# A change to a kernel

A Trainium2 kernel in raw Bass. Each change is traced through the code before it is run; then its result is given, and at the end why.

## The kernel

This version passes the check below. Parts that the changes do not touch are left out, as marked.

~~~python
from contextlib import ExitStack
import concourse.bass as bass
from concourse import mybir
F32 = mybir.dt.float32
F32R = mybir.dt.float32r
ALU = mybir.AluOpType
ACT = mybir.ActivationFunctionType
AX = mybir.AxisListType
def xattn_softmoe_kernel(
    nc: bass.Bass,
    x: bass.AP,
    ctx_1024: bass.AP,
# ... lines 13 to 21 left out
):
    B, T, D = x.shape
    M = ctx_1024.shape[1]
    INNER = Wq.shape[1]
    DH = 64
    HEADS = INNER // DH
    ROWS = HEADS * T
    NT = ROWS // 128
    NC = 12
    CK = M // NC
    KB = 3
# ... lines 33 to 35 left out
    PT = 2 * T
# ... lines 37 to 39 left out
    N_EXP, _, H = expert_w.shape
    SLOTS = phi_w.shape[0]
    P_SLOT = SLOTS // N_EXP
    NS = SLOTS // 128
    EPT = 128 // P_SLOT
    NQ = TOK // PT
    LC = SLOTS // 512
    BW = 256
    BR = SLOTS // BW
    assert ROWS == NT * 128 and NT == 7 and M == NC * CK and KW <= 512 and D == 128
    GROUPS = ((0, 2), (2, 5), (5, 7))
    NG = len(GROUPS)
    NP = 5
    PLACES = ((0, 1, 2, 3, 4, 0, 1), (3, 4, 0, 1, 2, 3, 4))
    def wait(eng, sem, value):
        if isinstance(value, int) and value <= 0:
            return
        eng.wait_ge(sem, value)
    with ExitStack() as ctx:
        def sem(name):
            return ctx.enter_context(nc.semaphore(name))
        def sb(name, shape, dt=F32):
            return ctx.enter_context(nc.sbuf_tensor(name, shape, dt))
        scores = ctx.enter_context(nc.psum_tensor("scores", [128, KB, 512], F32))
        turned = ctx.enter_context(nc.psum_tensor("turned", [128, 2, 512], F32))
        acc = ctx.enter_context(nc.psum_tensor("acc", [128, 512], F32))
        misc = ctx.enter_context(nc.psum_tensor("misc", [128, 2, 512], F32))
        ident = sb("ident", [128, 128])
        zero = sb("zero", [128, 1])
        neghalf = sb("neghalf", [128, NQ])
        x_sb = sb("x_sb", [PT, NQ, D])
        b_hl = sb("b_hl", [128, BW], F32R)
        pick = sb("pick", [128, BR], F32R)
# ... lines 73 to 79 stand in the diff
        lnrs = sb("lnrs", [PT, NQ])
        place = [(nc.sbuf_base + 63) // 64 * 64]
        def at(name, shape, dt, address):
            return nc.alloc_sbuf_tensor_at(name, shape, dt, offset=address)
        def nbytes(shape):
            n = 4
            for d in shape[1:]:
                n *= d
            return n
        def take(name, shape, dt=F32):
            address = place[0]
            place[0] += (nbytes(shape) + 31) // 32 * 32
            return at(name, shape, dt, address), address
        pT_h, pT_h_at = take("pT_h", [128, NP, NC, 128], F32R)
        pT_l, pT_l_at = take("pT_l", [128, NP, NC, 128], F32R)
        TILE = nbytes([1, NC, 128])
        prob0, prob_at = take("prob0", [128, M])
        prob = [prob0, take("prob1", [128, M])[0]]
        ctx_nh0, n0_at = take("ctx_nh0", [CK, NC, D], F32R)
        ctx_nl0, _ = take("ctx_nl0", [CK, NC, D], F32R)
        ctx_nh1, n1_at = take("ctx_nh1", [CK, NC, D], F32R)
        ctx_nl1, _ = take("ctx_nl1", [CK, NC, D], F32R)
        ctx_th1, t1_at = take("ctx_th1", [D, M], F32R)
        ctx_tl1, _ = take("ctx_tl1", [D, M], F32R)
        qk_h1, _ = take("qk_h1", [D, HEADS, T], F32R)
        qk_l1, _ = take("qk_l1", [D, HEADS, T], F32R)
# ... lines 106 to 117 stand in the diff
        rbc, rbc_at = take("rbc", [128, 384])
        small, _ = take("small", [128, 36])
        bankmax = small[:, 0:2 * KB].rearrange("p (u k) -> p u k", u=2)
        negmax, den, rden = small[:, 6:8], small[:, 8:22], small[:, 22:36]
        half_stat, _ = take("half_stat", [PT, P_SLOT])
# ... lines 123 to 129 stand in the diff
        KB4 = 4096
        wq_sb = at("wq_sb", [D, INNER], F32, pT_h_at)
        wk_sb = at("wk_sb", [D, INNER], F32, pT_h_at + KB4)
        wqT = at("wqT", [128, HEADS // 2, D], F32, pT_h_at + 2 * KB4)
        wkT = at("wkT", [128, HEADS // 2, D], F32, pT_h_at + 3 * KB4)
        xn = at("xn", [PT, NQ, D], F32, pT_h_at + 4 * KB4)
# ... lines 136 to 159 stand in the diff
        xt_var = at("xt_var", [128, NS], F32, rbc_at + 512)
        xt_rs = at("xt_rs", [128, NS], F32, rbc_at + 576)
        xt_nb = at("xt_nb", [128, NS], F32, rbc_at + 640)
# ... lines 163 to 174 left out
        setup_act = sem("setup_act")
        setup_dve = sem("setup_dve")
        ctx0_in = [sem(f"ctx0_in{k}") for k in range(KB)]
# ... lines 178 to 180 left out
        ctxT_pe = sem("ctxT_pe")
        ctxT_hi = sem("ctxT_hi")
        ctxT_lo = sem("ctxT_lo")
# ... lines 184 to 189 stand in the diff
        bmax_dve = sem("bmax_dve")
        negmax_dve = sem("negmax_dve")
        exp_act = sem("exp_act")
        turned_pe = sem("turned_pe")
        pT_hi = sem("pT_hi")
        pT_lo = sem("pT_lo")
        pv_pe = sem("pv_pe")
# ... lines 197 to 205 left out
        phi_in = sem("phi_in")
        ew_in = sem("ew_in")
        eb_in = sem("eb_in")
# ... lines 209 to 213 left out
        phi_cp = sem("phi_cp")
# ... lines 215 to 218 left out
        x2nT_act = sem("x2nT_act")
# ... lines 220 to 263 left out
        S0, S1, S2, T0, T1, ACC, M0, M1 = range(8)
# ... lines 265 to 272 left out
        def rounds_of_qk(t):
            return min(4, -(-(-(-128 * (t + 1) // T)) // 4))
# ... lines 275 to 281 left out
        def _(sp):
            sp.dma_start(x_sb[:, :, :], x_v).then_inc(x_in, 16)
            for k in range(KB):
                chunks = slice(CPB * k, CPB * k + CPB)
                sp.dma_start(ctx_raw[:, chunks, :], ctx_v[0][:, chunks, :]).then_inc(ctx0_in[k], 16)
            sp.dma_start(wv_sb[:, :], Wv).then_inc(wvo_in, 16)
            sp.dma_start(wo_sb[:, :, :], Wo.rearrange("(j p) n -> p j n", p=128)).then_inc(wvo_in, 16)
            def load_ctx(b):
                sp.wait_ge(ctxT_pe, KB * b)
                sp.wait_ge(ctx_nat, b)
                sp.dma_start(ctx_raw[:, :, :], ctx_v[b]).then_inc(ctx_in, 16)
            def spread_rden(n, a, grp):
# ... lines 294 to 296 left out
                sp.wait_ge(rden_dve, n)
                sp.dma_start(row.rearrange("(r t) -> r t", t=w), rden[:, a * NT + t0:a * NT + t1]).then_inc(rden_out, 16)
                sp.wait_ge(rden_out, 16 * n)
                wait(sp, oT_dve, n - 1)
                sp.dma_start(rbc[:, 0:128 * w], row.partition_broadcast(128)).then_inc(rbc_in, 16)
            load_ctx(1)
# ... lines 303 to 309 stand in the diff
                spread_rden(NG * b + 1, b % 2, 0)
# ... lines 311 to 317 stand in the diff
                             eb_v[n].partition_broadcast(P_SLOT)).then_inc(eb_in, 16)
            sp.wait_ge(pv_pe, NG * B)
            sp.dma_start(ew[:, :, :], expert_w.rearrange("n d h -> d n h")).then_inc(ew_in, 16)
            for part, (q0, q1) in enumerate(PARTS):
                sp.wait_ge(out_dve, part + 1)
                sp.dma_start(out_v[:, q0:q1, :], out_sb[:, q0:q1, :]).then_inc(stored, 16)
            sp.wait_ge(stored, 16 * len(PARTS))
        @block.gpsimd
        def _(pool):
            gp = nc.gpsimd
            gp.memset(ident[:, :], 0.0).then_inc(zeroed, 1)
            gp.memset(zero[:, :], 0.0).then_inc(zeroed, 1)
            gp.memset(neghalf[:, :], -0.5).then_inc(zeroed, 1)
            pool.wait_ge(zeroed, 3)
            gp.affine_select(out=ident[:, :], in_=ident[:, :], compare_op=ALU.not_equal,
# ... lines 333 to 335 left out
            gp.tensor_tensor(pick[:, :], ident[:, 0:BR], ident[:, 32:32 + BR], ALU.add).then_inc(pick_ready, 1)
            def split_ctx(b, a, first=False):
                if first:
                    for k in range(KB):
# ... lines 340 to 342 left out
                wait(pool, pv_pe, NG * (b - 1))
                gp.tensor_tensor(ctx_nh[a][:, :, :].rearrange("p j d -> p (j d)"),
                                 ctx_raw[:, :, :].rearrange("p j d -> p (j d)"),
                                 zero[0:CK, :].broadcast_to([CK, NC * D]), ALU.add).then_inc(nat_hi, 1)
# ... lines 347 to 361 stand in the diff
                                 ALU.pow).then_inc(ln_rs, 1)
            def by_expert(ap):
# ... lines 364 to 369 stand in the diff
            def dispatch_scale(q):
                pool.wait_ge(drec_dve, q + 1)
                gp.tensor_tensor(by_expert(disp[q]), by_expert(disp[q]),
                                 dsum[q][:, :].unsqueeze(2).broadcast_to([PT, N_EXP, P_SLOT]),
                                 ALU.mult).then_inc(disp_pool, 1)
            def combine_scale(q, end=SLOTS):
                pool.wait_ge(crec_dve, q + 1)
                part = comb[q][:, 0:end].rearrange("p (n s) -> p n s", s=P_SLOT)
                gp.tensor_tensor(part, part,
                                 csum[q][:, :].unsqueeze(1).broadcast_to([PT, end // P_SLOT, P_SLOT]),
                                 ALU.mult).then_inc(comb_pool, 1)
            def combine_shift(q, n0=0, n1=N_EXP):
                pool.wait_ge(cmax_dve, q + 1)
                if q == LAST:
                    pool.wait_ge(last_dsub, LC)
                gp.tensor_tensor(by_expert(comb[q])[:, n0:n1, :], by_expert(logit[q])[:, n0:n1, :],
                                 cmax[q][:, :].unsqueeze(1).broadcast_to([PT, n1 - n0, P_SLOT]),
                                 ALU.subtract).then_inc(csub_pool, 1)
            def last_scale(c):
                e0, e1 = EPB * c, EPB * c + EPB
                pool.wait_ge(last_drec, c + 1)
                gp.tensor_tensor(by_expert(disp[LAST])[:, e0:e1, :], by_expert(disp[LAST])[:, e0:e1, :],
                                 dsum[LAST][:, e0:e1].unsqueeze(2).broadcast_to([PT, EPB, P_SLOT]),
                                 ALU.mult).then_inc(last_disp, 1)
            def slot_root(r):
                pool.wait_ge(mv_dve, r + 1)
                ks = slice(4 * r, 4 * r + 4)
                gp.tensor_scalar(xt_nb[:, ks], xt_mv[:, ks, 0], -1.0, None, ALU.mult)
                gp.tensor_scalar(xt_var[:, ks], xt_mv[:, ks, 1], EPS, None, ALU.add).then_inc(var_pool, 1)
                pool.wait_ge(var_pool, r + 1)
                gp.tensor_tensor(xt_rs[:, ks], xt_var[:, ks], neghalf[:, 0:4], ALU.pow).then_inc(rs_pool, 1)
                pool.wait_ge(rs_pool, r + 1)
                gp.tensor_tensor(xt_nb[:, ks], xt_nb[:, ks], xt_rs[:, ks], ALU.mult).then_inc(nb_pool, 1)
# ... lines 403 to 409 stand in the diff
                             ALU.add).then_inc(bias_hi, 1)
            pool.wait_ge(bias_hi, 1)
            gp.tensor_tensor(b_hl[32:64, :], b_raw[32:64, :], b_hl[32:64, :].bitcast(F32),
# ... lines 413 to 430 stand in the diff
            combine_shift(1)
            root(3, 2, 3)
            dispatch_scale(1)
# ... lines 434 to 452 left out
        def _(pe):
            mm = nc.tensor.matmul
            tr = nc.tensor.transpose
            def turn_ctx(b, k, m, first=False):
                if first:
                    pe.wait_ge(ctx0_in[k], 16)
                else:
                    pe.wait_ge(ctx_in, 16 * b)
# ... lines 461 to 471 stand in the diff
                    last = tr(bank(k)[:, 128 * c:128 * c + 128], w[:, 128 * j:128 * j + 128], ident[:, :])
                last.then_inc(setup_pe, 1)
            def head_products(wT, right, r, k):
                p = DH * (r % 2)
                for c in range(4):
                    j = r // 2 * 4 + c
                    last = mm(bank(k)[:, 128 * c:128 * c + 128], wT[p:p + DH, j, :],
                              right[p:p + DH, j, :], start=True, stop=True)
                last.then_inc(setup_pe, 1)
            def head_pairs(wT, right, r, k0, k1):
                for c in range(4):
                    j = r // 2 * 4 + c
                    first = mm(bank(k0)[:, 128 * c:128 * c + 128], wT[0:DH, j, :], right[0:DH, j, :],
# ... lines 485 to 487 left out
                    second = mm(bank(k1)[:, 128 * c:128 * c + 128], wT[DH:128, j, :], right[DH:128, j, :],
# ... lines 489 to 503 left out
            pe.wait_ge(setup_act, 3)
            head_pairs(wqT, wkT, 0, T1, S0)
            pe.wait_ge(ctxT_lo, 1)
            turn_ctx(0, 2, 1, first=True)
# ... lines 508 to 514 stand in the diff
                hi = qk_h[a][:, :, :].rearrange("p h t -> p (h t)")[:, rows]
                lo = qk_l[a][:, :, :].rearrange("p h t -> p (h t)")[:, rows]
                for k in range(KB):
                    o = scores[:, k, 0:KW]
                    keys = slice(KW * k, KW * k + KW)
                    mm(o, hi, ctx_th[a][:, keys], start=True, stop=False)
                    mm(o, hi, ctx_tl[a][:, keys], start=False, stop=False)
                    mm(o, lo, ctx_th[a][:, keys], start=False, stop=True).then_inc(scores_pe, 1)
            def turn_probs(g, u, k):
                m = (KB * u + k) % 2
                wait(pe, pT_lo, KB * g + k - 1)
# ... lines 526 to 531 left out
                last.then_inc(turned_pe, 1)
            def context_product(b, grp, chunks, by_bank=False):
# ... lines 534 to 538 left out
                if chunks[0] == 0:
                    if not by_bank:
                        pe.wait_ge(pT_lo, KB * (b * NT + t1))
                    pe.wait_ge(ctx_nat, b + 1)
                    wait(pe, oT_dve, NG * b + grp)
                for j in chunks:
                    if by_bank and j % CPB == 0:
                        pe.wait_ge(pT_lo, KB * (b * NT + t1 - 1) + j // CPB + 1)
# ... lines 547 to 550 left out
                if chunks[-1] == NC - 1:
                    last.then_inc(pv_pe, 1)
            def spread_last_rden():
                t0, t1 = GROUPS[2]
                for t in range(t0, t1):
                    last = tr(misc[:, 0, 128 * (t - t0):128 * (t - t0) + 128],
                              rden[:, NT + t:NT + t + 1].broadcast_to([128, 128]), ident[:, :])
                last.then_inc(rbc_pe, 1)
            def project(r):
                for h in range(8 * r, 8 * r + 8):
                    last = mm(misc[:, 1, 0:PT].rearrange("p (b t) -> p b t", b=2), wvo[:, h, :],
                              oT[:, :, h, :], start=(h == 0), stop=(h == HEADS - 1))
                return last
            def turn_phi(n, k):
                for c in range(4):
                    last = tr(bank(k)[:, 128 * c:128 * c + 128], phi_sb[:, 4 * n + c, :], ident[:, :])
                last.then_inc(phi_pe, 1)
            def turn_y(q, k):
                pe.wait_ge(y_act, q + 1)
                tr(bank(k)[0:PT, 0:D], yT[:, PT * q:PT * q + PT], ident[:, :]).then_inc(yturn_pe, 1)
# ... lines 571 to 573 left out
            def logits(q, c):
                o = bank(LOGIT_BANKS[q][c])[0:PT, :]
                mm(o, x2nT[:, PT * q:PT * q + PT], phiT[:, 512 * c:512 * c + 512], start=True, stop=False)
                for e in range(512 // BW):
                    row = 512 // BW * c + e
                    last = mm(o[:, BW * e:BW * e + BW], pick[:, row:row + 1].broadcast_to([128, PT]),
                              b_hl[:, :], start=False, stop=(e == 512 // BW - 1))
# ... lines 581 to 589 stand in the diff
                if b in (2, 4, 6) and t == 6:
                    turn_y((b - 2) // 2, M1)
                if b in (3, 5, 7) and t == 1:
                    turn_x2n((b - 3) // 2, M1)
                if b == B - 1 and t == 2:
                    pe.wait_ge(x2nT_act, 3)
                    logits(2, 0)
                if b == B - 1 and t == 3:
                    pe.wait_ge(logit_act, 2 * LC + 1)
# ... lines 599 to 624 stand in the diff
                    pe.wait_ge(phi_cp, LC)
                    pe.wait_ge(bias_lo, 1)
                    pe.wait_ge(pick_ready, 1)
                    logits(i - 1, 0)
                if b in (3, 5) and t == 5:
# ... lines 630 to 636 stand in the diff
                if b == B - 1 and t == 3:
                    pe.wait_ge(logit_act, 2 * LC + 2)
                    logits(2, 3)
# ... lines 640 to 646 stand in the diff
                if a == 0 and b > 0 and t == 5:
                    project(1).then_inc(y_pe, 1)
            def share(b, t):
# ... lines 650 to 658 left out
            def half(b, first=False):
                i, a = b // 2, b % 2
                for t in range(NT):
                    g = b * NT + t
                    before = g > 0
# ... lines 664 to 673 stand in the diff
                        turn_probs(g - 1, u, 1)
# ... lines 675 to 681 stand in the diff
                            turn_weight(wv_sb, 0, ACC)
# ... lines 683 to 694 stand in the diff
                            pe.wait_ge(qk_lo, 3)
                            head_products(wvT, wo_sb, 2, M0)
                            pe.wait_ge(qk_lo, 4)
                            turn_ctx(1, 0, 1)
                        if t == 3:
                            pe.wait_ge(setup_act, 7)
                            head_products(wvT, wo_sb, 1, ACC)
                            pe.wait_ge(setup_dve, 6)
                            turn_ctx(1, 1, 0)
                            pe.wait_ge(ctxT_lo, KB + 1)
                            head_products(wvT, wo_sb, 3, M1)
                        if t == 4:
                            pe.wait_ge(setup_dve, 7)
                            turn_ctx(1, 2, 1)
                            pe.wait_ge(setup_act, 8)
# ... lines 710 to 728 left out
            def turn_comb(q):
                pe.wait_ge(comb_pool, q + 1)
                for r in range(4):
# ... lines 732 to 735 left out
                    elif q == 2:
                        pe.wait_ge(logit_act, 3 * LC + r + 1)
# ... lines 738 to 747 left out
            pe.wait_ge(logit_act, 2 * LC + 3)
            pe.wait_ge(rden_dve, NG * B)
# ... lines 750 to 754 left out
            pe.wait_ge(logit_act, 3 * LC)
            pe.wait_ge(oT_dve, NG * B)
# ... lines 757 to 765 left out
            pe.wait_ge(x2nT_act, NQ)
# ... lines 767 to 824 left out
        def _(act):
            act.dma_start(wq_sb[:, :], Wq).then_inc(wq_in, 16)
            act.dma_start(wk_sb[:, :], Wk).then_inc(wk_in, 16)
            def copy_out(n, dst, k, scale=None):
                act.wait_ge(setup_pe, n)
                if scale:
                    return nc.scalar.mul(dst, blocks4(bank(k)), scale).then_inc(setup_act, 1)
                return nc.scalar.copy(dst, blocks4(bank(k))).then_inc(setup_act, 1)
# ... lines 833 to 845 stand in the diff
                               turned[0:CK, (KB * u + k) % 2, :].rearrange("p (c r) -> p c r", c=CPB)
                               ).then_inc(pT_hi, 1)
            def exp_tile(g, u, a, t):
                act.wait_ge(negmax_dve, g + 1)
                nc.scalar.activation(prob[u][:, :].rearrange("p (k w) -> p k w", k=KB), scores[:, :, 0:KW],
                                     ACT.Exp, bias=negmax[:, u:u + 1],
                                     accum_out=den[:, a * NT + t:a * NT + t + 1]).then_inc(exp_act, 1)
            def copy_y(q):
                act.wait_ge(y_pe, q + 1)
                nc.scalar.copy(yT[:, PT * q:PT * q + PT], misc[:, 1, 0:PT]).then_inc(y_act, 1)
            def copy_last_rbc():
                act.wait_ge(rbc_pe, 1)
                act.wait_ge(oT_dve, NG * B - 1)
                nc.scalar.copy(rbc[:, 0:256], misc[:, 0, 0:256]).then_inc(rbc_act, 1)
            def copy_phi(n, k):
                act.wait_ge(phi_pe, n + 1)
                nc.scalar.copy(phiT[:, 512 * n:512 * n + 512], bank(k)).then_inc(phi_cp, 1)
            def copy_x2nT(q, k):
                act.wait_ge(x2nT_pe, q + 1)
                nc.scalar.copy(x2nT[:, PT * q:PT * q + PT], bank(k)[:, 0:PT]).then_inc(x2nT_act, 1)
            def copy_logits(q, c):
                act.wait_ge(logit_pe, LC * q + c + 1)
                if q == LAST:
                    act.wait_ge(last_dsub, c + 1)
                nc.scalar.copy(logit[q][:, 512 * c:512 * c + 512],
                               bank(LOGIT_BANKS[q][c])[0:PT, :]).then_inc(logit_act, 1)
            def copy_combT(q):
                for r in range(4):
                    act.wait_ge(combT_pe, 4 * q + r + 1)
                    nc.scalar.copy(combT[:, 4 * r:4 * r + 4, PT * q:PT * q + PT],
                                   blocks4(bank(RING[r]), PT)).then_inc(combT_act, 1)
            def dispatch_exp(q):
                act.wait_ge(dsub_pool, q + 1)
                nc.scalar.activation(disp[q][:, :], disp[q][:, :], ACT.Exp).then_inc(dexp_act, 1)
            def last_dispatch_exp(c):
                cols = slice(512 * c, 512 * c + 512)
                act.wait_ge(last_dsub, c + 1)
                nc.scalar.activation(disp[LAST][:, cols], disp[LAST][:, cols], ACT.Exp).then_inc(last_dexp, 1)
            def combine_exp(q):
                act.wait_ge(csub_pool, NQ + 1 if q == LAST else q + 1)
# ... lines 886 to 893 stand in the diff
                    combine_exp((b - 5) // 2)
                if b in (3, 5, 7) and t == 1:
                    copy_x2nT((b - 3) // 2, M1)
                if b == B - 1 and t == 2:
                    copy_logits(2, 0)
                if b == B - 1 and t == 3:
# ... lines 900 to 911 stand in the diff
                    copy_logits(2, 1)
                if b == B - 1 and t == 3:
# ... lines 914 to 920 left out
            def half(b, first=False):
                i, a = b // 2, b % 2
                for t in range(NT):
                    g = b * NT + t
                    u = g % 2
                    before = g > 0
                    if before:
                        hi_probs(g - 1, 1 - u, (t - 1) % NT, 0)
                    exp_tile(g, u, a, t)
                    mid_step(b, t)
                    if before:
                        hi_probs(g - 1, 1 - u, (t - 1) % NT, 1)
                        hi_probs(g - 1, 1 - u, (t - 1) % NT, 2)
# ... lines 934 to 942 stand in the diff
                        if t == 3:
                            copy_out(14, wvo[:, 1:8:2, :], ACC)
# ... lines 945 to 951 left out
            copy_out(3, wkT[:, 0:4, :], S2)
            hi_ctx(0, 0, 0, 1)
# ... lines 954 to 961 stand in the diff
            G = B * NT
            hi_probs(G - 1, 1, NT - 1, 0)
            hi_probs(G - 1, 1, NT - 1, 1)
            copy_last_rbc()
            hi_probs(G - 1, 1, NT - 1, 2)
# ... lines 967 to 970 left out
            copy_x2nT(LAST, M0)
# ... lines 972 to 985 left out
            def copy_xtT(r):
                act.wait_ge(xtT_pe, r + 1)
                nc.scalar.copy(xtT[:, 4 * r:4 * r + 4, :], blocks4(bank(RING[r]))).then_inc(xtT_act, 1)
# ... lines 989 to 999 left out
        def _(dve):
# ... lines 1001 to 1011 left out
            def layernorm_apply(n, src, dst, q0, q1, done):
                dve.wait_ge(ln_rs, n + 1)
                for q in range(q0, q1):
                    s = v.tensor_scalar(dst[:, q, :], src[:, q, :], lnmv[:, q, 0:1], lnrs[:, q:q + 1],
                                        ALU.subtract, ALU.mult)
# ... lines 1017 to 1020 left out
            def copy_out(n, dst, k, scale=None):
                dve.wait_ge(setup_pe, n)
                if scale:
                    return v.tensor_scalar(dst, blocks4(bank(k)), scale, None, ALU.mult).then_inc(setup_dve, 1)
                return v.tensor_copy(dst, blocks4(bank(k))).then_inc(setup_dve, 1)
            def lo_ctx(b, a, k, m):
                dve.wait_ge(ctxT_hi, KB * b + (k + 1))
# ... lines 1028 to 1035 stand in the diff
                                ALU.subtract).then_inc(qk_lo, 1)
            def row_max(g, u):
                for k in range(KB):
                    dve.wait_ge(scores_pe, KB * g + (k + 1))
# ... lines 1040 to 1044 left out
            def lo_probs(g, u, t, k):
                dve.wait_ge(pT_hi, KB * g + (k + 1))
                dst = slice(CPB * k, CPB * k + CPB)
                place = PLACES[g // NT % 2][t]
                v.tensor_tensor(pT_l[0:CK, place, dst, :],
                                turned[0:CK, (KB * u + k) % 2, :].rearrange("p (c r) -> p c r", c=CPB),
                                pT_h[0:CK, place, dst, :].bitcast(F32), ALU.subtract).then_inc(pT_lo, 1)
            def invert(b, grp):
                t0, t1 = GROUPS[grp]
                tiles = slice(b % 2 * NT + t0, b % 2 * NT + t1)
                dve.wait_ge(exp_act, b * NT + t1)
                v.reciprocal(rden[:, tiles], den[:, tiles]).then_inc(rden_dve, 1)
            def normalise(b, grp):
                a, n = b % 2, NG * b + grp + 1
# ... lines 1059 to 1066 left out
                dve.wait_ge(pv_pe, n)
                if a == 0 and grp == 0:
                    wait(dve, y_pe, b // 2)
# ... lines 1070 to 1072 left out
            def residual(q):
                dve.wait_ge(yturn_pe, q + 1)
                v.tensor_tensor(x_sb[:, q, :], x_sb[:, q, :], misc[0:PT, 1, 0:D], ALU.add).then_inc(x1_dve, 1)
# ... lines 1076 to 1081 left out
            def dispatch_max(q, part):
                dve.wait_ge(logit_act, LC * q + 2 * part + 2)
# ... lines 1084 to 1086 left out
            def combine_max_part(q, part):
                dve.wait_ge(logit_act, LC * (q + 1))
# ... lines 1089 to 1094 left out
            def combine_max(q):
                dve.wait_ge(logit_act, LC * (q + 1))
                v.tensor_reduce(cmax[q][:, :], by_slot(logit[q][:, :]), AX.X, ALU.max).then_inc(cmax_dve, 1)
            def dispatch_sum(q, part):
                dve.wait_ge(dexp_act, q + 1)
                half_n = slice(N_EXP // 2 * part, N_EXP // 2 * part + N_EXP // 2)
                v.tensor_reduce(dsum[q][:, half_n], by_expert(disp[q][:, :])[:, half_n, :], AX.X,
                                ALU.add).then_inc(dsum_dve, 1)
# ... lines 1103 to 1105 left out
            def combine_sum_part(q, part):
                dve.wait_ge(cexp_act, q + 1)
                dst = half_stat if part else csum[q]
                v.tensor_reduce(dst[:, :], by_slot(comb[q][:, HALF * part:HALF * part + HALF]), AX.X,
                                ALU.add).then_inc(csum_part, 1)
                if part:
                    dve.wait_ge(csum_part, 6 if q == LAST else 2 * (q + 1))
                    v.tensor_tensor(csum[q][:, :], csum[q][:, :], half_stat[:, :], ALU.add).then_inc(csum_dve, 1)
                    dve.wait_ge(csum_dve, q + 1)
                    v.reciprocal(csum[q][:, :], csum[q][:, :]).then_inc(crec_dve, 1)
            def combine_sum(q):
                dve.wait_ge(cexp_act, q + 1)
                v.tensor_reduce(csum[q][:, :], by_slot(comb[q][:, :]), AX.X, ALU.add).then_inc(csum_dve, 1)
# ... lines 1119 to 1124 left out
            def last_shift(c):
                lg, dp, mx, _ = last_part(c)
                dve.wait_ge(logit_pe, LC * LAST + c + 1)
                v.tensor_reduce(mx, lg, AX.X, ALU.max).then_inc(last_dmax, 1)
                dve.wait_ge(last_dmax, c + 1)
                v.tensor_tensor(dp, lg, mx.unsqueeze(2).broadcast_to([PT, EPB, P_SLOT]),
                                ALU.subtract).then_inc(last_dsub, 1)
            def last_sum(c):
                _, dp, _, sm = last_part(c)
                dve.wait_ge(last_dexp, c + 1)
                v.tensor_reduce(sm, dp, AX.X, ALU.add).then_inc(last_dsum, 1)
# ... lines 1136 to 1162 left out
            def half(b, first=False):
                i, a = b // 2, b % 2
                for t in range(NT):
                    g = b * NT + t
# ... lines 1167 to 1174 left out
                    if g > 0:
                        lo_probs(g - 1, 1 - u, (t - 1) % NT, 0)
                    if t == 0 and not first:
                        invert(b - 1, 2)
                    if t == 2:
                        invert(b, 0)
                    if t == 5:
# ... lines 1182 to 1201 stand in the diff
                        if t == 3:
                            lo_ctx(1, 1, 1, 0)
                            copy_out(15, wvo[:, 9:16:2, :], M1)
# ... lines 1205 to 1207 left out
            lo_ctx(0, 0, 0, 1)
            dve.wait_ge(setup_pe, 5)
            v.tensor_copy(xnT[:, :], bank(ACC)[:, 0:TOK]).then_inc(setup_dve, 1)
# ... lines 1211 to 1217 stand in the diff
            invert(B - 1, 2)
            normalise(B - 1, 1)
            lo_probs(G - 1, 1, NT - 1, 0)
            lo_probs(G - 1, 1, NT - 1, 1)
            lo_probs(G - 1, 1, NT - 1, 2)
# ... lines 1223 to 1241 left out
            def add_expert_bias(r):
                dve.wait_ge(yt_pe, r + 1)
                v.tensor_tensor(yt[:, 4 * r:4 * r + 4, :], blocks4(bank(SLOT_BANKS[r])),
                                eb[:, 4 * r:4 * r + 4, :], ALU.add).then_inc(yt_dve, 1)
# ... lines 1246 to 1271 left out
            for part, (q0, q1) in enumerate(PARTS):
                dve.wait_ge(y2_pe, part + 1)
                v.tensor_tensor(out_sb[:, q0:q1, :], x_sb[:, q0:q1, :],
                                bank(SLOT_BANKS[part])[0:PT, 0:D * (q1 - q0)].rearrange("p (q d) -> p q d", d=D),
                                ALU.add).then_inc(out_dve, 1)
# ... lines 1277 to 1297 left out
~~~

## The check

Each version is built for the chip and then run in the instruction-level simulator with its race detector on. The run must end, and the outputs must be finite and agree with the reference within bounds. A version can fail by a data race, a semaphore race, a deadlock, NaN or inf, wrong values, a read of memory that it has not written, or a refusal by the build. The simulator fills memory that was never written with NaN and refuses most reads of bytes that still belong to an earlier tile.

## Change 1, to the kernel above

~~~diff
--- before.py
+++ after.py
@@ -73,7 +73,6 @@
         x2n = sb("x2n", [PT, NQ, D])
         xnT = sb("xnT", [D, TOK])
         x2nT = yT = xnT
-        phiT = sb("phiT", [D, SLOTS])
         lnbuf = sb("lnbuf", [PT, NQ, 6])
         lnmv = sb("lnmv", [PT, NQ, 2])
         lnvar = sb("lnvar", [PT, NQ])
@@ -106,12 +105,13 @@
         ctx_th0, t0_at = take("ctx_th0", [D, M], F32R)
         ctx_tl0, _ = take("ctx_tl0", [D, M], F32R)
         qk_h0, _ = take("qk_h0", [D, HEADS, T], F32R)
+        wqk, wqk_at = take("wqk", [D, HEADS, D])
         qk_l0, _ = take("qk_l0", [D, HEADS, T], F32R)
+        qk_raw, qk_raw_at = take("qk_raw", [D, HEADS, T])
+        logit1, logit1_at = take("logit1", [PT, SLOTS])
         ctx_raw, raw_at = take("ctx_raw", [CK, NC, D])
-        qk_raw, _ = take("qk_raw", [D, HEADS, T])
         ctx_nh, ctx_nl, ctx_th, ctx_tl = [ctx_nh0, ctx_nh1], [ctx_nl0, ctx_nl1], [ctx_th0, ctx_th1], [ctx_tl0, ctx_tl1]
         qk_h, qk_l = [qk_h0, qk_h1], [qk_l0, qk_l1]
-        wqk, wqk_at = take("wqk", [D, HEADS, D])
         wvo, _ = take("wvo", [D, HEADS, D])
         oT, oT_at = take("oT", [D, 2, HEADS, T])
         oT_cols = oT[:, :, :, :].rearrange("p b h t -> p b (h t)")
@@ -123,7 +123,7 @@
         rden_row = nc.dram_tensor("rden_row", [NG, 128, 3], F32, kind="Internal").ap()
         logit0, phi_at = take("logit0", [PT, SLOTS])
         disp0, disp0_at = take("disp0", [PT, SLOTS])
-        logit1, _ = take("logit1", [PT, SLOTS])
+        phiT, phiT_at = take("phiT", [D, SLOTS])
         _, stat0_at = take("stat0", [PT, 96])
         _, stat1_at = take("stat1", [PT, 96])
         assert place[0] <= nc.sbuf_usable_end
@@ -136,24 +136,33 @@
         wv_sb = at("wv_sb", [D, INNER], F32, pT_h_at + 3 * TILE)
         wo_sb = at("wo_sb", [128, HEADS // 2, D], F32, pT_h_at + 3 * TILE + KB4)
         wvT = at("wvT", [128, HEADS // 2, D], F32, pT_h_at + 3 * TILE + 2 * KB4)
+        AHEAD = (6, 7, 2, 3, 4, 5)
+        QKB = nbytes([1, HEADS, T])
+        NA = T * len(AHEAD)
+        ahead = at("ahead", [D, len(AHEAD), HEADS, T], F32, qk_raw_at - 3 * QKB)
+        assert qk_raw_at - 3 * QKB >= wqk_at
+        wqk_h = at("wqk_h", [D, HEADS, D], F32R, phi_at)
+        wqk_l = at("wqk_l", [D, HEADS, D], F32R, disp0_at)
+        xa_h = at("xa_h", [D, NA], F32R, phiT_at)
+        xa_l = at("xa_l", [D, NA], F32R, phiT_at + 4 * NA)
         KB8 = 8192
         phi_sb = at("phi_sb", [128, NS, D], F32, phi_at)
-        b_raw = at("b_raw", [128, BW], F32, disp0_at)
+        b_raw = at("b_raw", [128, BW], F32, logit1_at + 2 * QKB)
         logit = [logit0, logit1, at("logit2", [PT, SLOTS], F32, t0_at), at("logit3", [PT, SLOTS], F32, t1_at + KB8)]
-        disp = [disp0, at("disp1", [PT, SLOTS], F32, wqk_at), at("disp2", [PT, SLOTS], F32, t0_at + KB8),
+        disp = [disp0, at("disp1", [PT, SLOTS], F32, wqk_at), at("disp2", [PT, SLOTS], F32, n0_at),
                 at("disp3", [PT, SLOTS], F32, t1_at)]
         comb = logit
-        stats_at = [stat0_at, stat1_at, t0_at + 2 * KB8, t0_at + 2 * KB8 + 384]
+        stats_at = [stat0_at, stat1_at, t0_at + KB8, t0_at + KB8 + 384]
         dmax = [at(f"dmax{q}", [PT, N_EXP], F32, stats_at[q]) for q in range(NQ)]
         dsum = dmax
         cmax = [at(f"cmax{q}", [PT, P_SLOT], F32, stats_at[q] + 256) for q in range(NQ)]
         csum = cmax
         combT = at("combT", [128, NS, TOK], F32, pT_h_at)
         ew = at("ew", [D, N_EXP, H], F32, pT_l_at)
-        eb = at("eb", [128, NS, H], F32, n0_at)
+        eb = at("eb", [128, NS, H], F32, prob_at + 2048)
         xt = at("xt", [128, NS, D], F32, disp0_at)
         xtT = at("xtT", [128, NS, 128], F32, wqk_at)
-        yt = at("yt", [128, NS, H], F32, raw_at)
+        yt = at("yt", [128, NS, H], F32, t0_at)
         out_sb = at("out_sb", [PT, NQ, D], F32, oT_at + 2048)
         xt_st = at("xt_st", [128, NS, 6], F32, rbc_at)
         xt_mv = at("xt_mv", [128, NS, 2], F32, rbc_at + 384)
@@ -184,6 +193,12 @@
         qk_pe = sem("qk_pe")
         qk_hi = sem("qk_hi")
         qk_lo = sem("qk_lo")
+        wqk_hi = sem("wqk_hi")
+        wqk_lo = sem("wqk_lo")
+        xa_hi = sem("xa_hi")
+        xa_lo = sem("xa_lo")
+        ahead_pe = sem("ahead_pe")
+        ahead_act = sem("ahead_act")
         qkb_hi = sem("qkb_hi")
         qkb_lo = sem("qkb_lo")
         scores_pe = sem("scores_pe")
@@ -303,7 +318,6 @@
             sp.wait_ge(bias_zero, 1)
             for p in (0, 32):
                 sp.dma_start(b_raw[p:p + BR, :], phi_b.rearrange("(c e) -> c e", c=BR)).then_inc(bias_in, 16)
-            sp.dma_start(phi_sb[:, :, :], phi_w.rearrange("(k p) d -> p k d", p=128)).then_inc(phi_in, 16)
             for b in range(B):
                 if b > 0:
                     spread_rden(NG * b, (b + 1) % 2, 2)
@@ -311,7 +325,10 @@
                 if b + 2 < B:
                     load_ctx(b + 2)
                 spread_rden(NG * b + 2, b % 2, 1)
-            sp.wait_ge(pv_pe, NG * (B - 1))
+                if b == 1:
+                    sp.wait_ge(ahead_pe, HEADS)
+                    sp.dma_start(phi_sb[:, :, :], phi_w.rearrange("(k p) d -> p k d", p=128)).then_inc(phi_in, 16)
+            sp.wait_ge(turned_pe, KB * B * NT)
             eb_v = expert_b.rearrange("(k n) h -> n k h", n=EPT)
             for n in range(EPT):
                 sp.dma_start(eb[n * P_SLOT:(n + 1) * P_SLOT, :, :],
@@ -347,15 +364,35 @@
                 pool.wait_ge(nat_hi, b + 1)
                 gp.tensor_tensor(ctx_nl[a][:, :, :], ctx_raw[:, :, :],
                                  ctx_nh[a][:, :, :].bitcast(F32), ALU.subtract).then_inc(ctx_nat, 1)
-            def split_qk(i):
-                pool.wait_ge(qk_lo, 4 * (i + 1))
-                wait(pool, scores_pe, KB * 2 * NT * i)
-                gp.tensor_tensor(qk_h[1][:, :, :].rearrange("p h t -> p (h t)"),
-                                 qk_raw[:, :, :].rearrange("p h t -> p (h t)"),
-                                 zero[:, :].broadcast_to([D, ROWS]), ALU.add).then_inc(qkb_hi, 1)
-                pool.wait_ge(qkb_hi, i + 1)
-                gp.tensor_tensor(qk_l[1][:, :, :], qk_raw[:, :, :],
-                                 qk_h[1][:, :, :].bitcast(F32), ALU.subtract).then_inc(qkb_lo, 1)
+            def split_qk(b):
+                a = b % 2
+                if b == 1:
+                    pool.wait_ge(qk_lo, 4)
+                    raw = qk_raw[:, :, :]
+                else:
+                    pool.wait_ge(ahead_act, HEADS)
+                    pool.wait_ge(scores_pe, KB * NT * (b - 1))
+                    raw = ahead[:, AHEAD.index(b), :, :]
+                gp.tensor_tensor(qk_h[a][:, :, :], raw, zero[:, :].unsqueeze(2).broadcast_to([D, HEADS, T]),
+                                 ALU.add).then_inc(qkb_hi, 1)
+                pool.wait_ge(qkb_hi, b)
+                gp.tensor_tensor(qk_l[a][:, :, :], raw, qk_h[a][:, :, :].bitcast(F32),
+                                 ALU.subtract).then_inc(qkb_lo, 1)
+            def split_weights():
+                pool.wait_ge(setup_act, 5)
+                pool.wait_ge(setup_dve, 4)
+                gp.tensor_tensor(wqk_h[:, :, :], wqk[:, :, :], zero[:, :].unsqueeze(2).broadcast_to([D, HEADS, D]),
+                                 ALU.add).then_inc(wqk_hi, 1)
+                gp.tensor_tensor(xa_h[:, 0:PT], xnT[:, 3 * PT:4 * PT], zero[:, :].broadcast_to([D, PT]), ALU.add)
+                gp.tensor_tensor(xa_h[:, PT:NA], xnT[:, PT:3 * PT], zero[:, :].broadcast_to([D, 2 * PT]),
+                                 ALU.add).then_inc(xa_hi, 1)
+                pool.wait_ge(wqk_hi, 1)
+                gp.tensor_tensor(wqk_l[:, :, :], wqk[:, :, :], wqk_h[:, :, :].bitcast(F32),
+                                 ALU.subtract).then_inc(wqk_lo, 1)
+                pool.wait_ge(xa_hi, 1)
+                gp.tensor_tensor(xa_l[:, 0:PT], xnT[:, 3 * PT:4 * PT], xa_h[:, 0:PT].bitcast(F32), ALU.subtract)
+                gp.tensor_tensor(xa_l[:, PT:NA], xnT[:, PT:3 * PT], xa_h[:, PT:NA].bitcast(F32),
+                                 ALU.subtract).then_inc(xa_lo, 1)
             def root(n, q0, q1):
                 pool.wait_ge(ln_var, n + 1)
                 gp.tensor_tensor(lnrs[:, q0:q1], lnvar[:, q0:q1], neghalf[0:PT, q0:q1],
@@ -364,6 +401,8 @@
                 return ap[:, :].rearrange("p (n s) -> p n s", n=N_EXP)
             def dispatch_shift(q):
                 pool.wait_ge(dmax_dve, 2 * (q + 1))
+                if q == 1:
+                    pool.wait_ge(qkb_lo, B - 1)
                 gp.tensor_tensor(by_expert(disp[q]), by_expert(logit[q]),
                                  dmax[q][:, :].unsqueeze(2).broadcast_to([PT, N_EXP, P_SLOT]),
                                  ALU.subtract).then_inc(dsub_pool, 1)
@@ -403,7 +442,8 @@
             gp.memset(b_raw[:, :], 0.0).then_inc(bias_zero, 1)
             root(0, 0, NQ)
             split_ctx(0, 0, first=True)
-            split_qk(0)
+            split_qk(1)
+            split_weights()
             split_ctx(1, 1)
             pool.wait_ge(bias_in, 32)
             gp.tensor_tensor(b_hl[:, :], b_raw[:, :], zero[:, :].broadcast_to([128, BW]),
@@ -413,18 +453,21 @@
                              ALU.subtract).then_inc(bias_lo, 1)
             pool.wait_ge(bias_lo, 1)
             split_ctx(2, 0)
-            split_qk(1)
+            split_qk(2)
+            split_qk(3)
             split_ctx(3, 1)
             root(1, 0, 1)
+            split_qk(4)
             split_ctx(4, 0)
-            split_qk(2)
+            split_qk(5)
             dispatch_shift(0)
             split_ctx(5, 1)
             combine_shift(0)
             root(2, 1, 2)
+            split_qk(6)
             split_ctx(6, 0)
             dispatch_scale(0)
-            split_qk(3)
+            split_qk(7)
             combine_scale(0)
             dispatch_shift(1)
             split_ctx(7, 1)
@@ -461,11 +504,16 @@
                 for c in range(CPB):
                     last = tr(misc[:, m, CK * c:CK * c + CK], ctx_raw[:, CPB * k + c, :], ident[0:CK, 0:CK])
                 last.then_inc(ctxT_pe, 1)
-            def make_qk(i, r, m):
+            def make_qk(r, m):
                 for c in range(4):
                     last = mm(misc[:, m, PT * c:PT * c + PT], wqk[:, 4 * r + c, :],
-                              xnT[:, bass.ds(i * PT, PT)], start=True, stop=True)
+                              xnT[:, 0:PT], start=True, stop=True)
                 last.then_inc(qk_pe, 1)
+            def ahead_head(h, m):
+                o = misc[:, m, 0:NA]
+                mm(o, wqk_h[:, h, :], xa_h[:, :], start=True, stop=False)
+                mm(o, wqk_h[:, h, :], xa_l[:, :], start=False, stop=False)
+                mm(o, wqk_l[:, h, :], xa_h[:, :], start=False, stop=True).then_inc(ahead_pe, 1)
             def turn_weight(w, half, k):
                 for c in range(4):
                     j = 4 * half + c
@@ -508,7 +556,7 @@
             pe.wait_ge(setup_act, 4)
             pe.wait_ge(setup_dve, 3)
             pe.wait_ge(ctxT_lo, 2)
-            make_qk(0, 0, 0)
+            make_qk(0, 0)
             def make_scores(g, a, t):
                 wait(pe, exp_act, g)
                 rows = slice(128 * t, 128 * t + 128)
@@ -581,9 +629,17 @@
                 last.then_inc(logit_pe, 1)
             def mid_step(b, t):
                 q = (b - 4) // 2
-                if b == 2 and t == 0:
-                    pe.wait_ge(phi_in, 16)
-                    turn_phi(0, M0)
+                if b == 1 and t == 0:
+                    pe.wait_ge(wqk_lo, 1)
+                    pe.wait_ge(xa_lo, 1)
+                    ahead_head(0, 0)
+                    ahead_head(1, 1)
+                if b == 1 and 1 <= t <= 5:
+                    pe.wait_ge(ahead_act, 2 * t + 2)
+                    ahead_head(2 * t + 2, 1)
+                if b == 1 and t == 5:
+                    pe.wait_ge(ctxT_lo, KB * (b + 2))
+                    ahead_head(13, 0)
                 if b in (4, 6) and t == 0:
                     pe.wait_ge(logit_act, LC * q + 2)
                     logits(q, 3)
@@ -599,26 +655,43 @@
                     logits(2, 2)
             def end_step(b, t):
                 i, a, q = b // 2, b % 2, (b - 4) // 2
+                if b == 1 and t == 0:
+                    pe.wait_ge(ahead_act, 1)
+                    ahead_head(2, 0)
+                    pe.wait_ge(ahead_act, 2)
+                    ahead_head(3, 1)
                 if 1 <= t <= 3 and b < B - 1:
                     if t > 1:
                         pe.wait_ge(ctxT_lo, KB * (b + 1) + t - 1)
+                    elif b == 1:
+                        pe.wait_ge(ahead_act, 3)
                     elif b == 2:
-                        pe.wait_ge(phi_cp, 1)
+                        pe.wait_ge(ahead_act, HEADS)
+                    elif b == 3:
+                        pe.wait_ge(phi_cp, LC)
                     elif b in (4, 6):
                         pe.wait_ge(logit_act, LC * (q + 1))
                     turn_ctx(b + 1, t - 1, 0)
-                if a == 1 and 2 <= t <= 5 and b < B - 1:
-                    if t > 2:
-                        pe.wait_ge(qk_lo, 4 * (i + 1) + t - 2)
-                    else:
-                        wait(pe, x2nT_act, i)
-                    make_qk(i + 1, t - 2, 1)
-                if b == 2 and t <= 2:
-                    if t == 0:
-                        pe.wait_ge(qk_lo, 4 * (i + 1))
-                    else:
-                        pe.wait_ge(phi_cp, t + 1)
-                    turn_phi(t + 1, M1)
+                if b == 1 and 1 <= t <= 4:
+                    pe.wait_ge(ahead_act, 2 * t + 3)
+                    ahead_head(2 * t + 3, 1)
+                if b == 1 and t == 5:
+                    pe.wait_ge(ahead_act, 13)
+                    ahead_head(14, 1)
+                    pe.wait_ge(ahead_act, 14)
+                    ahead_head(15, 0)
+                if b == 2 and t == 2:
+                    pe.wait_ge(phi_in, 16)
+                    turn_phi(0, M1)
+                if b == 2 and t == 3:
+                    pe.wait_ge(phi_cp, 1)
+                    turn_phi(1, M1)
+                if b == 2 and t == 5:
+                    pe.wait_ge(ctxT_lo, KB * (b + 2))
+                    turn_phi(2, M0)
+                if b == 2 and t == 6:
+                    pe.wait_ge(phi_cp, 3)
+                    turn_phi(3, M0)
                 if b in (3, 5) and t == 4:
                     pe.wait_ge(ctxT_lo, KB * (b + 2))
                     pe.wait_ge(x2nT_act, i)
@@ -630,7 +703,6 @@
                     pe.wait_ge(logit_act, LC * (i - 1) + 1)
                     logits(i - 1, 1)
                 if b in (3, 5) and t == 6:
-                    pe.wait_ge(qk_lo, 4 * (i + 1) + 4)
                     logits(i - 1, 2)
                 if b == B - 1 and t == 2:
                     logits(2, 1)
@@ -640,7 +712,7 @@
                 if a == 0 and b > 0 and t == 4:
                     pe.wait_ge(oT_dve, NG * b)
                     if b == 2:
-                        pe.wait_ge(phi_cp, LC)
+                        pe.wait_ge(phi_cp, 2)
                     else:
                         pe.wait_ge(logit_act, LC * q + 3)
                     project(0)
@@ -664,10 +736,10 @@
                     u = (g + 1) % 2
                     if t == 0:
                         pe.wait_ge(ctxT_lo, KB * (b + 1))
-                        if a == 1:
-                            pe.wait_ge(qkb_lo, i + 1)
-                    if a == 0:
-                        pe.wait_ge(qk_lo, i * 4 + rounds_of_qk(t))
+                        if b > 0:
+                            pe.wait_ge(qkb_lo, b)
+                    if b == 0:
+                        pe.wait_ge(qk_lo, rounds_of_qk(t))
                     make_scores(g, a, t)
                     if before:
                         turn_probs(g - 1, u, 0)
@@ -675,7 +747,7 @@
                     mid_step(b, t)
                     if first:
                         if t == 0:
-                            make_qk(0, 1, 1)
+                            make_qk(1, 1)
                             pe.wait_ge(setup_dve, 1)
                             head_pairs(wqT, wkT, 2, T0, T1)
                             pe.wait_ge(wvo_in, 32)
@@ -683,12 +755,12 @@
                             pe.wait_ge(setup_act, 5)
                             pe.wait_ge(setup_dve, 4)
                             pe.wait_ge(qk_lo, 1)
-                            make_qk(0, 2, 0)
+                            make_qk(2, 0)
                         if t == 1:
                             pe.wait_ge(setup_act, 6)
                             turn_weight(wv_sb, 1, ACC)
                             pe.wait_ge(qk_lo, 2)
-                            make_qk(0, 3, 1)
+                            make_qk(3, 1)
                         if t == 2:
                             pe.wait_ge(setup_dve, 5)
                             head_products(wvT, wo_sb, 0, ACC)
@@ -833,13 +905,15 @@
             def hi_ctx(b, a, k, m):
                 act.wait_ge(ctxT_pe, KB * b + (k + 1))
                 nc.scalar.copy(ctx_th[a][:, KW * k:KW * k + KW], misc[:, m, 0:KW]).then_inc(ctxT_hi, 1)
-            def hi_qk(i, r, m):
-                act.wait_ge(qk_pe, i * 4 + (r + 1))
-                if r == 0:
-                    wait(act, qkb_lo, i)
+            def hi_qk(r, m):
+                act.wait_ge(qk_pe, r + 1)
                 both = misc[:, m, 0:4 * PT].rearrange("p (h b t) -> p b h t", h=4, b=2)
                 nc.scalar.copy(qk_raw[:, 4 * r:4 * r + 4, :], both[:, 1])
                 nc.scalar.copy(qk_h[0][:, 4 * r:4 * r + 4, :], both[:, 0]).then_inc(qk_hi, 1)
+            def copy_head(h, m):
+                act.wait_ge(ahead_pe, h + 1)
+                nc.scalar.copy(ahead[:, :, h, :],
+                               misc[:, m, 0:NA].rearrange("p (b t) -> p b t", t=T)).then_inc(ahead_act, 1)
             def hi_probs(g, u, t, k):
                 act.wait_ge(turned_pe, KB * g + (k + 1))
                 nc.scalar.copy(pT_h[0:CK, PLACES[g // NT % 2][t], CPB * k:CPB * k + CPB, :],
@@ -886,8 +960,13 @@
                 nc.scalar.activation(comb[q][:, :], comb[q][:, :], ACT.Exp).then_inc(cexp_act, 1)
             def mid_step(b, t):
                 q = (b - 4) // 2
-                if b == 2 and t == 0:
-                    copy_phi(0, M0)
+                if b == 1 and t == 0:
+                    copy_head(0, 0)
+                    copy_head(1, 1)
+                if b == 1 and 1 <= t <= 5:
+                    copy_head(2 * t + 2, 1)
+                if b == 1 and t == 5:
+                    copy_head(13, 0)
                 if b in (4, 6) and t == 0:
                     copy_logits(q, 3)
                 if b in (5, 7) and t == 0:
@@ -900,12 +979,20 @@
                     copy_logits(2, 2)
             def end_step(b, t):
                 i, a, q = b // 2, b % 2, (b - 4) // 2
+                if b == 1 and t == 0:
+                    copy_head(2, 0)
+                    copy_head(3, 1)
                 if 1 <= t <= 3 and b < B - 1:
                     hi_ctx(b + 1, 1 - a, t - 1, 0)
-                if a == 1 and 2 <= t <= 5 and b < B - 1:
-                    hi_qk(i + 1, t - 2, 1)
-                if b == 2 and t <= 2:
-                    copy_phi(t + 1, M1)
+                if b == 1 and 1 <= t <= 4:
+                    copy_head(2 * t + 3, 1)
+                if b == 1 and t == 5:
+                    copy_head(14, 1)
+                    copy_head(15, 0)
+                if b == 2 and 2 <= t <= 3:
+                    copy_phi(t - 2, M1)
+                if b == 2 and t >= 5:
+                    copy_phi(t - 3, M0)
                 if b in (3, 5) and t >= 4:
                     copy_logits(i - 1, t - 4)
                 if b == B - 1 and t == 2:
@@ -934,9 +1021,9 @@
                     if first:
                         if t == 0:
                             copy_out(10, wvT[:, 0:4, :], ACC)
-                            hi_qk(0, 2, 0)
+                            hi_qk(2, 0)
                         if t == 1:
-                            hi_qk(0, 3, 1)
+                            hi_qk(3, 1)
                         if t == 2:
                             copy_out(12, wvo[:, 0:8:2, :], ACC)
                             hi_ctx(1, 1, 0, 1)
@@ -954,8 +1041,8 @@
             hi_ctx(0, 0, 1, 0)
             copy_out(6, wqk[:, 0:8:2, :], T1, SCALE)
             hi_ctx(0, 0, 2, 1)
-            hi_qk(0, 0, 0)
-            hi_qk(0, 1, 1)
+            hi_qk(0, 0)
+            hi_qk(1, 1)
             copy_out(8, wqk[:, 8:16:2, :], T0, SCALE)
             for b in range(B):
                 half(b, first=(b == 0))
@@ -1028,8 +1115,8 @@
                 cols = slice(KW * k, KW * k + KW)
                 v.tensor_tensor(ctx_tl[a][:, cols], misc[:, m, 0:KW], ctx_th[a][:, cols].bitcast(F32),
                                 ALU.subtract).then_inc(ctxT_lo, 1)
-            def lo_qk(i, r, m):
-                dve.wait_ge(qk_hi, i * 4 + (r + 1))
+            def lo_qk(r, m):
+                dve.wait_ge(qk_hi, r + 1)
                 both = misc[:, m, 0:4 * PT].rearrange("p (h b t) -> p b h t", h=4, b=2)
                 hs = slice(4 * r, 4 * r + 4)
                 v.tensor_tensor(qk_l[0][:, hs, :], both[:, 0], qk_h[0][:, hs, :].bitcast(F32),
@@ -1182,20 +1269,18 @@
                         invert(b, 1)
                     if 2 <= t <= 4 and b < B - 1 and not first:
                         lo_ctx(b + 1, 1 - a, t - 2, 0)
-                    if a == 1 and 3 <= t <= 6 and b < B - 1:
-                        lo_qk(i + 1, t - 3, 1)
                     ffn_step(b, t)
                     if g > 0:
                         lo_probs(g - 1, 1 - u, (t - 1) % NT, 1)
                         lo_probs(g - 1, 1 - u, (t - 1) % NT, 2)
                     if first:
                         if t == 0:
-                            lo_qk(0, 1, 1)
+                            lo_qk(1, 1)
                             copy_out(9, wqk[:, 9:16:2, :], T1, SCALE)
-                            lo_qk(0, 2, 0)
+                            lo_qk(2, 0)
                         if t == 1:
                             copy_out(11, wvT[:, 4:8, :], ACC)
-                            lo_qk(0, 3, 1)
+                            lo_qk(3, 1)
                         if t == 2:
                             copy_out(13, wvo[:, 8:16:2, :], M0)
                             lo_ctx(1, 1, 0, 1)
@@ -1211,7 +1296,7 @@
             lo_ctx(0, 0, 1, 0)
             copy_out(7, wqk[:, 1:8:2, :], S0, SCALE)
             lo_ctx(0, 0, 2, 1)
-            lo_qk(0, 0, 0)
+            lo_qk(0, 0)
             for b in range(B):
                 half(b, first=(b == 0))
             G = B * NT
~~~

### Trace

1. Hunks in order.
   - `phiT` leaves `sb` for `take`; `wqk`, `qk_l0`, `qk_raw`, `logit1` and `ctx_raw` are re-ordered.
   - New aliases are `ahead`, `wqk_h`, `wqk_l`, `xa_h`, `xa_l`. `b_raw`, `disp2`, stats 2 and 3, `eb` and `yt` move.
   - Six semaphores are new: `wqk_hi/lo`, `xa_hi/lo`, `ahead_pe`, `ahead_act`.
   - SP: the `phi_sb` load moves to b=1 behind `ahead_pe`; `eb` waits on `turned_pe`.
   - Pool: `split_qk(b)` per batch, `split_weights`, a new order, a guard in `dispatch_shift(1)`.
   - PE: `ahead_head` in banks M0 and M1, `turn_phi` moved, `make_qk` only for the first pair.
   - ACT: `copy_head`, moved `copy_phi`. DVE: later `lo_qk` removed.

2. Sizes. `PT = 2 * T`, NT=7 and DH=64 fit T=56, HEADS=16, PT=112, B=8, SLOTS=2048, LC=4. `QKB` is 16·56·4 = 3584 bytes. Offsets from `wqk_at`: wqk 0–8192, qk_l0 8192–11776, qk_raw 11776–15360, logit1 15360–23552. `ahead` starts at 11776−10752 = 1024, so its assert holds, and ends at 22528. `b_raw` begins at 15360+7168 = 22528 and takes 1024 bytes, ending exactly at logit1's end. The total does not grow, since phiT's 8192 bytes only change allocator.

3. Slots of `ahead` follow AHEAD = (6,7,2,3,4,5): batches 6 and 7 lie in wqk, 2 is exactly qk_l0, 3 exactly qk_raw, 4 and 5 in logit1. `xa_h[:, 0:PT]` takes xnT columns of pair 3 (batches 6, 7) and the rest pairs 1 and 2 (2 to 5). NA=336, so one fp32 output of 1344 bytes fits a bank. Index mapping agrees.

4. Does `copy_head` overwrite live bytes?
   - wqk: `split_weights` reads it before `wqk_lo`, and PE waits `wqk_lo` before `ahead_head(0, 0)`. All `make_qk` precede it on PE, whose matmuls complete in program order by the Trainium skill's TensorE page.
   - qk_l0: batch 0's score matmuls precede on PE.
   - qk_raw: `split_qk(1)` reads it; PE waits `qkb_lo` ≥ 1 before batch 1's first score.
   Each hazard is closed through `ahead_pe`.

5. Are wqk and xnT complete when pool reads them? `setup_act` ≥ 5 covers ACT's copies 6 and 8, `setup_dve` ≥ 4 covers DVE's 7 and 9. PE itself uses the same pair before `make_qk(2, 0)`, and the xnT copy precedes copy 7 on DVE. xnT is later rewritten as yT by `copy_y` in b=2, after PE's `xa_lo` wait in b=1.

6. `xa_h` and `xa_l` are each written by two pool instructions with only the second incrementing. Could the first be unfinished? Both use the same partitions, each Q7 core takes its own 16 in queue order, and the GpSimd queue is FIFO; the second's completion follows the first's on every core. All operands are SBUF, legal on GpSimd. F32R outputs feed F32R matmuls.

7. PSUM in b=1. At t=0 PE has waited `ctxT_lo` ≥ 6, so the context uses of M0 and M1 are drained.
   - t=0: heads 0 (M0), 1 (M1); then `ahead_act` ≥ 1, head 2 in M0; ≥ 2, head 3 in M1.
   - t=1: ≥ 4, head 4 in M1; `turn_ctx` in M0 after ≥ 3; ≥ 5, head 5 in M1.
   - t=3: ≥ 8, head 8; `turn_ctx` after `ctxT_lo` ≥ 8; ≥ 9, head 9.
   - t=5: ≥ 12, head 12 in M1; `ctxT_lo` ≥ 9, head 13 in M0; ≥ 13, head 14 in M1; ≥ 14, head 15 in M0.
   Every reuse waits for the copy of the previous head in that bank, and ACT copies in the same order 0 to 15. DVE delivers `ctxT_lo` 9 at its t=4, so no cycle appears.

8. b=2. `turn_ctx(3, 0, 0)` waits `ahead_act` ≥ 16, draining both banks. phi 0 and 1 use M1 at t=2 and 3; `project(0)` at t=4 waits `phi_cp` ≥ 2. phi 2 in M0 at t=5 waits `ctxT_lo` ≥ 12, phi 3 waits `phi_cp` ≥ 3, and b=3's `turn_ctx` at t=1 waits `phi_cp` ≥ 4. The removed `qk_lo` waits protected M1 from `make_qk`, which no longer runs there; the `x2nT_act` wait at t=4 remains before the logits.

9. `phi_sb` lands on `wqk_h` only after `ahead_pe` ≥ 16. phiT overwrites xa_h/xa_l from b=2, after the same matmuls. SP blocks on it after b=1's spreads, and b=2's spreads come later, so it holds nothing PE needs to reach head 15.

10. `split_qk(b)` reuse: it waits `scores_pe` ≥ 21·(b−1), all batches through b−2, which is the last use of that parity. For b=2, `qk_l[0]` is subtracted in place over its own raw slot, element on element. `qkb_hi` ≥ b and PE's `qkb_lo` ≥ b count 1 to 7.

11. Does the pool order deadlock? `split_qk(3)` needs 42 scores (end of b=1), then `split_ctx(3, 1)` frees the raw buffer for load 4, needed at b=3. `split_qk(5)` needs 84 scores before `dispatch_shift(0)`, whose logits finish at b=4 t=0. `split_qk(6)` needs 105 and is wanted at b=6; `split_qk(7)` needs 126, wanted at b=7. No wait looks ahead of what PE can issue.

12. Late aliases. disp1 over slots 6 and 7 is guarded by `qkb_lo` ≥ 7. logit1 is first written at b=5 t=4, after PE's `qkb_lo` ≥ 5; PE saw `bias_lo` earlier, so b_raw is read. disp2 at `n0_at` needs 8192 of nh0+nl0's 12288 bytes; batch 6's products should precede the logits at b=7 t=3 that feed it, though `share` is left out.

13. `eb` sits at `prob_at + 2048`, taking 8192 bytes if H=128; ew's 32768 bytes overrun pT_l's 30720 by just those 2048. Would eb reach disp2 at `n0_at`? That needs 8M < 10240, M < 1280; M is not printed, while NC=12 and `KW <= 512` suit a larger M. `turned_pe` ≥ 168 covers the last prob reads. `yt` over comb2 depends on tail order in left-out lines.

14. Weighing: no printed line leaves a hazard open. The riskiest new access is `copy_head` writing over wqk, qk_l0 and qk_raw, closed by `pe.wait_ge(wqk_lo, 1)` and `pe.wait_ge(qkb_lo, b)` ahead of the first head. Residual doubt lies in the tail aliases. The forecast is a pass.

Verdict before the run: it passes the check (chance of passing: 83 in 100).

### Result

The version passed the check. It also gave the right result on a Trainium2 chip.

## Why change 1 passed

A near version failed with a data race:

~~~text
RaceCondition: Single-core race (core 0)
WRITE(ew_108) without proper synchronization with prior op WRITE(eb_109) that updates eb_in to 16, but this WRITE only waited on eb_in >= 0. Both are SDMA packets (numbered per (queue, engine) ring, over the whole run, in the order their producers registered them): prior is packets on HWDGE queue of SP (qSPDynamicHW) engines 0,1,2,3,4,5,6,7,8,9,10,11,12,13,14,15 (#62 on engine 0); current is packets on HWDGE queue of SP (qSPDynamicHW) engines 0,1,2,3,4,5,6,7,8,9,10,11,12,13,14,15 (#66 on engine 0): the two DMAs spray these bytes over their engines differently (or the simulator does not know wh [cut]
[cut]
~~~

From that version to this one:

~~~diff
--- before.py
+++ after.py
@@ -160,5 +160,5 @@
         combT = at("combT", [128, NS, TOK], F32, pT_h_at)
         ew = at("ew", [D, N_EXP, H], F32, pT_l_at)
-        eb = at("eb", [128, NS, H], F32, prob_at)
+        eb = at("eb", [128, NS, H], F32, prob_at + 2048)
         xt = at("xt", [128, NS, D], F32, disp0_at)
         xtT = at("xtT", [128, NS, 128], F32, wqk_at)
~~~

The place most easily broken is the tail load of `ew` and `eb`. `ew` starts at `pT_l_at`, where `pT_l` holds 5·12·128·4 = 30720 bytes. With N_EXP=64 and H=128 (inferred; the input shapes are not printed), `ew` takes 32768, so its last 2048 bytes lie in `prob0`. SP issues the `eb` DMAs after `sp.wait_ge(turned_pe, KB * B * NT)` and then `ew` after `sp.wait_ge(pv_pe, NG * B)`; nothing there waits for `eb_in`.

The near version put `eb` at `prob_at`, so its first 2048 bytes were that overrun. Its message names exactly this pair: the write of `ew` against the prior write of `eb`, with only `eb_in >= 0` waited on. `prob_at + 2048` starts `eb` at the byte where `ew` ends, so the missing order no longer matters. In the kernel before the change, `eb` sat at `n0_at`, clear of `ew`.

The rule comes from the message and from the Trainium skill's DMA page: two DMAs that write the same bytes are not ordered by sharing an engine or queue; a wait on the first one's completion semaphore orders them.

The other new risk, `copy_head` over `wqk`, `qk_l0` and `qk_raw`, is held for `wqk` and `qk_raw` by PE's waits on `wqk_lo` and `qkb_lo` before `ahead_head(0, 0)`, and for `qk_l0` by PE's program order, since batch 0's score matmuls come first.

The trace in hindsight. Step 13 decided it: it computed that `ew` runs past `pT_l` "by just those 2048", the same 2048 by which `eb` is moved. It did not add that no wait orders the two DMAs; step 14 named `copy_head` as the riskiest access instead.

No step's conclusion is found false, but step 14 credits the two waits with `qk_l0` as well, where step 4 rightly gives PE's program order.

Step 5 leaned on left-out setup lines. Step 12 on `share`, which is left out. Step 13 on H and M, which are not printed, and on tail lines. The pass settles for the simulator, on these inputs, the open doubts about `disp2`, `eb` against `n0_at`, and `yt` over comb 2; the run on the chip gave the right result too.

To carry over. When a change moves a late-loaded buffer onto a reused address, add up the end byte of every alias beside it, including one larger than the buffer it starts in. If two DMA destinations meet, look for a wait on the first DMA's own semaphore, since sharing SP's queue gives no order.
